# Cross-attention phases: reordered software pipeline, layer-norm halves interleaved across tiles, and a separate residual load for the second layer

A Trainium2 kernel in raw Bass, reviewed for correctness before it was run.

## The reference

~~~python
import numpy as np
import jax
import jax.numpy as jnp
def _softmax(x, axis=-1):
    return jax.nn.softmax(x, axis=axis)
def _gelu(x):
    return jax.nn.gelu(x, approximate=True)
def _silu(x):
    return jax.nn.silu(x)
def _sigmoid(x):
    return jax.nn.sigmoid(x)
def _layernorm(x, axis=-1, eps=1e-05):
    m = jnp.mean(x, axis=axis, keepdims=True)
    v = jnp.var(x, axis=axis, keepdims=True)
    return (x - m) / jnp.sqrt(v + eps)
def _scatter_add(tgt, idx, src, axis=0):
    return tgt.at[idx].add(src)
def _segment_sum(src, seg, n):
    return jax.ops.segment_sum(src, seg, n)
kernel_name = 'mk_xattn_seq_d2_seqx_r2_835238'
def setup_inputs(seed: int=0):
    np.random.seed(seed)
    _w = jnp.asarray
    def _rec_inputs():
        import jax
        import jax.numpy as jnp
        _rk = jax.random.key(seed)
        x = -1.394e-06 + 0.9999 * jax.random.normal(jax.random.fold_in(_rk, 1), (2, 2048, 512), jnp.float32)
        _lenS = 2048 - jax.random.randint(jax.random.fold_in(_rk, 7), (2,), 0, max(1, 2048 // 4) + 1, jnp.int32)
        _lenS2 = 77 - jax.random.randint(jax.random.fold_in(_rk, 8), (2,), 0, max(1, 77 // 4) + 1, jnp.int32)
        _ctx_1024P = jax.random.normal(jax.random.fold_in(_rk, 11), (2, 16, 512), jnp.float32)
        _ctx_1024c = jax.random.dirichlet(jax.random.fold_in(_rk, 511), 0.3 * jnp.ones((16,), jnp.float32), (2, 77))
        _ctx_1024t = jnp.einsum('bsk,bkd->bsd', _ctx_1024c, _ctx_1024P)
        _ctx_1024t = _ctx_1024t * jax.lax.rsqrt(jnp.mean(jnp.square(_ctx_1024t)) + 1e-12) * 0.953939
        ctx_1024 = 0.000241658 + 0.999772 * (_ctx_1024t + 0.3 * jax.random.normal(jax.random.fold_in(_rk, 611), (2, 77, 512), jnp.float32))
        return (x, ctx_1024)
    x, ctx_1024 = _rec_inputs()
    def _L0_xattn_setup():
        import jax, jax.numpy as jnp
        import numpy as np
        D = 512
        H = 16
        DF = 4 * D
        LQ, LKV, B = (1024, 2048, 2)
        EPS = 1e-05
        def _ln(x, g, b):
            mu = jnp.mean(x, axis=-1, keepdims=True)
            var = jnp.mean(jnp.square(x - mu), axis=-1, keepdims=True)
            return (x - mu) * jax.lax.rsqrt(var + EPS) * g + b
        def _mha(q, k, v, wq, wk, wv, wo):
            q = q @ wq.T
            k = k @ wk.T
            v = v @ wv.T
            b, lq, _ = q.shape
            lv = v.shape[1]
            qh = q.reshape(b, lq, H, -1).transpose(0, 2, 1, 3)
            kh = k.reshape(b, lv, H, -1).transpose(0, 2, 1, 3)
            vh = v.reshape(b, lv, H, -1).transpose(0, 2, 1, 3)
            dh = qh.shape[-1]
            scores = jnp.einsum('bhqd,bhkd->bhqk', qh, kh) / jnp.sqrt(jnp.float32(dh))
            attn = jax.nn.softmax(scores, axis=-1)
            o = jnp.einsum('bhqk,bhkd->bhqd', attn, vh)
            o = o.transpose(0, 2, 1, 3).reshape(b, lq, -1)
            return o @ wo.T
        key = jax.random.key(seed)
        kid = [0]
        def nrm(shape, s=1.0):
            kid[0] += 1
            return jax.random.normal(jax.random.fold_in(key, kid[0]), shape, dtype=jnp.float32) * s
        inp = {'q': nrm((B, LQ, D)), 'k': nrm((B, LKV, D)), 'v': nrm((B, LKV, D)), 'sa_wq': nrm((D, D), 0.02), 'sa_wk': nrm((D, D), 0.02), 'sa_wv': nrm((D, D), 0.02), 'sa_wo': nrm((D, D), 0.02), 'ca_wq': nrm((D, D), 0.02), 'ca_wk': nrm((D, D), 0.02), 'ca_wv': nrm((D, D), 0.02), 'ca_wo': nrm((D, D), 0.02), 'g_sa': jnp.ones((D,), jnp.float32), 'b_sa': jnp.zeros((D,), jnp.float32), 'g_qca': jnp.ones((D,), jnp.float32), 'b_qca': jnp.zeros((D,), jnp.float32), 'g_kca': jnp.ones((D,), jnp.float32), 'b_kca': jnp.zeros((D,), jnp.float32), 'g_vca': jnp.ones((D,), jnp.float32), 'b_vca': jnp.zeros((D,), jnp.float32), 'g_out': jnp.ones((D,), jnp.float32), 'b_out': jnp.zeros((D,), jnp.float32), 'ffn_w1': nrm((DF, D), 0.02), 'ffn_b1': jnp.zeros((DF,), jnp.float32), 'ffn_w2': nrm((D, DF), 0.02), 'ffn_b2': jnp.zeros((D,), jnp.float32)}
        return inp
    _L0_xattn_all = _L0_xattn_setup()
    _L0_xattn_in = {k: v for k, v in _L0_xattn_all.items() if k in ('sa_wq', 'sa_wk', 'sa_wv', 'sa_wo', 'ca_wq', 'ca_wk', 'ca_wv', 'ca_wo', 'g_sa', 'b_sa', 'g_qca', 'b_qca', 'g_kca', 'b_kca', 'g_vca', 'b_vca', 'g_out', 'b_out', 'ffn_w1', 'ffn_b1', 'ffn_w2', 'ffn_b2')}
    del _L0_xattn_all
    def _L1_xattn_setup():
        import jax, jax.numpy as jnp
        import numpy as np
        D_MODEL = 512
        N_HEADS = 16
        D_K = D_MODEL // N_HEADS
        LN_EPS = 1e-05
        def _attention(query, key_value, W_qkv, b_qkv, W_o, b_o, ln_gamma, ln_beta):
            B, Sq, _ = query.shape
            Skv = key_value.shape[1]
            Wq, Wk, Wv = (W_qkv[:D_MODEL], W_qkv[D_MODEL:2 * D_MODEL], W_qkv[2 * D_MODEL:])
            bq, bk, bv = (b_qkv[:D_MODEL], b_qkv[D_MODEL:2 * D_MODEL], b_qkv[2 * D_MODEL:])
            Q = (query @ Wq.T + bq).reshape(B, Sq, N_HEADS, D_K).transpose(0, 2, 1, 3)
            K = (key_value @ Wk.T + bk).reshape(B, Skv, N_HEADS, D_K).transpose(0, 2, 1, 3)
            V = (key_value @ Wv.T + bv).reshape(B, Skv, N_HEADS, D_K).transpose(0, 2, 1, 3)
            scores = jnp.einsum('bhqd,bhkd->bhqk', Q.astype(jnp.float32), K.astype(jnp.float32))
            scores = scores / np.sqrt(D_K)
            attn = jax.nn.softmax(scores, axis=-1)
            context = jnp.einsum('bhqk,bhkd->bhqd', attn, V.astype(jnp.float32)).astype(query.dtype)
            context = context.transpose(0, 2, 1, 3).reshape(B, Sq, D_MODEL)
            output = context @ W_o.T + b_o
            x = output + query
            mu = jnp.mean(x, axis=-1, keepdims=True)
            var = jnp.mean(jnp.square(x - mu), axis=-1, keepdims=True)
            return (x - mu) / jnp.sqrt(var + LN_EPS) * ln_gamma + ln_beta
        key = jax.random.key(seed)
        ks = jax.random.split(key, 8)
        B, Sq, Skv = (2, 1024, 1024)
        scale = 1.0 / np.sqrt(D_MODEL)
        return {'query': jax.random.normal(ks[0], (B, Sq, D_MODEL), dtype=jnp.float32), 'key_value': jax.random.normal(ks[1], (B, Skv, D_MODEL), dtype=jnp.float32), 'W_qkv': jax.random.normal(ks[2], (3 * D_MODEL, D_MODEL), dtype=jnp.float32) * scale, 'b_qkv': jax.random.normal(ks[3], (3 * D_MODEL,), dtype=jnp.float32) * 0.01, 'W_o': jax.random.normal(ks[4], (D_MODEL, D_MODEL), dtype=jnp.float32) * scale, 'b_o': jax.random.normal(ks[5], (D_MODEL,), dtype=jnp.float32) * 0.01, 'ln_gamma': jnp.ones((D_MODEL,), dtype=jnp.float32), 'ln_beta': jnp.zeros((D_MODEL,), dtype=jnp.float32)}
    _L1_xattn_all = _L1_xattn_setup()
    _L1_xattn_in = {k: v for k, v in _L1_xattn_all.items() if k in ('W_qkv', 'b_qkv', 'W_o', 'b_o', 'ln_gamma', 'ln_beta')}
    del _L1_xattn_all
    return {'x': x, 'ctx_1024': ctx_1024, 'L0_xattn_sa_wq': _L0_xattn_in['sa_wq'], 'L0_xattn_sa_wk': _L0_xattn_in['sa_wk'], 'L0_xattn_sa_wv': _L0_xattn_in['sa_wv'], 'L0_xattn_sa_wo': _L0_xattn_in['sa_wo'], 'L0_xattn_ca_wq': _L0_xattn_in['ca_wq'], 'L0_xattn_ca_wk': _L0_xattn_in['ca_wk'], 'L0_xattn_ca_wv': _L0_xattn_in['ca_wv'], 'L0_xattn_ca_wo': _L0_xattn_in['ca_wo'], 'L0_xattn_g_sa': _L0_xattn_in['g_sa'], 'L0_xattn_b_sa': _L0_xattn_in['b_sa'], 'L0_xattn_g_qca': _L0_xattn_in['g_qca'], 'L0_xattn_b_qca': _L0_xattn_in['b_qca'], 'L0_xattn_g_kca': _L0_xattn_in['g_kca'], 'L0_xattn_b_kca': _L0_xattn_in['b_kca'], 'L0_xattn_g_vca': _L0_xattn_in['g_vca'], 'L0_xattn_b_vca': _L0_xattn_in['b_vca'], 'L0_xattn_g_out': _L0_xattn_in['g_out'], 'L0_xattn_b_out': _L0_xattn_in['b_out'], 'L0_xattn_ffn_w1': _L0_xattn_in['ffn_w1'], 'L0_xattn_ffn_b1': _L0_xattn_in['ffn_b1'], 'L0_xattn_ffn_w2': _L0_xattn_in['ffn_w2'], 'L0_xattn_ffn_b2': _L0_xattn_in['ffn_b2'], 'L1_xattn_W_qkv': _L1_xattn_in['W_qkv'], 'L1_xattn_b_qkv': _L1_xattn_in['b_qkv'], 'L1_xattn_W_o': _L1_xattn_in['W_o'], 'L1_xattn_b_o': _L1_xattn_in['b_o'], 'L1_xattn_ln_gamma': _L1_xattn_in['ln_gamma'], 'L1_xattn_ln_beta': _L1_xattn_in['ln_beta']}
def reference(x, ctx_1024, L0_xattn_sa_wq, L0_xattn_sa_wk, L0_xattn_sa_wv, L0_xattn_sa_wo, L0_xattn_ca_wq, L0_xattn_ca_wk, L0_xattn_ca_wv, L0_xattn_ca_wo, L0_xattn_g_sa, L0_xattn_b_sa, L0_xattn_g_qca, L0_xattn_b_qca, L0_xattn_g_kca, L0_xattn_b_kca, L0_xattn_g_vca, L0_xattn_b_vca, L0_xattn_g_out, L0_xattn_b_out, L0_xattn_ffn_w1, L0_xattn_ffn_b1, L0_xattn_ffn_w2, L0_xattn_ffn_b2, L1_xattn_W_qkv, L1_xattn_b_qkv, L1_xattn_W_o, L1_xattn_b_o, L1_xattn_ln_gamma, L1_xattn_ln_beta):
    import jax
    import jax.numpy as jnp
    def _L0_xattn_ref(q, k, v, sa_wq, sa_wk, sa_wv, sa_wo, ca_wq, ca_wk, ca_wv, ca_wo, g_sa, b_sa, g_qca, b_qca, g_kca, b_kca, g_vca, b_vca, g_out, b_out, ffn_w1, ffn_b1, ffn_w2, ffn_b2):
        import jax, jax.numpy as jnp
        import numpy as np
        D = 512
        H = 16
        DF = 4 * D
        LQ, LKV, B = (1024, 2048, 2)
        EPS = 1e-05
        def _ln(x, g, b):
            mu = jnp.mean(x, axis=-1, keepdims=True)
            var = jnp.mean(jnp.square(x - mu), axis=-1, keepdims=True)
            return (x - mu) * jax.lax.rsqrt(var + EPS) * g + b
        def _mha(q, k, v, wq, wk, wv, wo):
            q = q @ wq.T
            k = k @ wk.T
            v = v @ wv.T
            b, lq, _ = q.shape
            lv = v.shape[1]
            qh = q.reshape(b, lq, H, -1).transpose(0, 2, 1, 3)
            kh = k.reshape(b, lv, H, -1).transpose(0, 2, 1, 3)
            vh = v.reshape(b, lv, H, -1).transpose(0, 2, 1, 3)
            dh = qh.shape[-1]
            scores = jnp.einsum('bhqd,bhkd->bhqk', qh, kh) / jnp.sqrt(jnp.float32(dh))
            attn = jax.nn.softmax(scores, axis=-1)
            o = jnp.einsum('bhqk,bhkd->bhqd', attn, vh)
            o = o.transpose(0, 2, 1, 3).reshape(b, lq, -1)
            return o @ wo.T
        q = _ln(q, g_sa, b_sa)
        q = q + _mha(q, q, q, sa_wq, sa_wk, sa_wv, sa_wo)
        q = _ln(q, g_qca, b_qca)
        k = _ln(k, g_kca, b_kca)
        v = _ln(v, g_vca, b_vca)
        q = q[..., :D] + _mha(q, k, v, ca_wq, ca_wk, ca_wv, ca_wo)
        h = _ln(q, g_out, b_out)
        h = jax.nn.relu(h @ ffn_w1.T + ffn_b1) @ ffn_w2.T + ffn_b2
        return q + h
    def _L1_xattn_ref(query, key_value, W_qkv, b_qkv, W_o, b_o, ln_gamma, ln_beta):
        import jax, jax.numpy as jnp
        import numpy as np
        D_MODEL = 512
        N_HEADS = 16
        D_K = D_MODEL // N_HEADS
        LN_EPS = 1e-05
        def _attention(query, key_value, W_qkv, b_qkv, W_o, b_o, ln_gamma, ln_beta):
            B, Sq, _ = query.shape
            Skv = key_value.shape[1]
            Wq, Wk, Wv = (W_qkv[:D_MODEL], W_qkv[D_MODEL:2 * D_MODEL], W_qkv[2 * D_MODEL:])
            bq, bk, bv = (b_qkv[:D_MODEL], b_qkv[D_MODEL:2 * D_MODEL], b_qkv[2 * D_MODEL:])
            Q = (query @ Wq.T + bq).reshape(B, Sq, N_HEADS, D_K).transpose(0, 2, 1, 3)
            K = (key_value @ Wk.T + bk).reshape(B, Skv, N_HEADS, D_K).transpose(0, 2, 1, 3)
            V = (key_value @ Wv.T + bv).reshape(B, Skv, N_HEADS, D_K).transpose(0, 2, 1, 3)
            scores = jnp.einsum('bhqd,bhkd->bhqk', Q.astype(jnp.float32), K.astype(jnp.float32))
            scores = scores / np.sqrt(D_K)
            attn = jax.nn.softmax(scores, axis=-1)
            context = jnp.einsum('bhqk,bhkd->bhqd', attn, V.astype(jnp.float32)).astype(query.dtype)
            context = context.transpose(0, 2, 1, 3).reshape(B, Sq, D_MODEL)
            output = context @ W_o.T + b_o
            x = output + query
            mu = jnp.mean(x, axis=-1, keepdims=True)
            var = jnp.mean(jnp.square(x - mu), axis=-1, keepdims=True)
            return (x - mu) / jnp.sqrt(var + LN_EPS) * ln_gamma + ln_beta
        return _attention(query, key_value, W_qkv, b_qkv, W_o, b_o, ln_gamma, ln_beta)
    x = _L0_xattn_ref(x, ctx_1024, ctx_1024, L0_xattn_sa_wq, L0_xattn_sa_wk, L0_xattn_sa_wv, L0_xattn_sa_wo, L0_xattn_ca_wq, L0_xattn_ca_wk, L0_xattn_ca_wv, L0_xattn_ca_wo, L0_xattn_g_sa, L0_xattn_b_sa, L0_xattn_g_qca, L0_xattn_b_qca, L0_xattn_g_kca, L0_xattn_b_kca, L0_xattn_g_vca, L0_xattn_b_vca, L0_xattn_g_out, L0_xattn_b_out, L0_xattn_ffn_w1, L0_xattn_ffn_b1, L0_xattn_ffn_w2, L0_xattn_ffn_b2)
    x = _L1_xattn_ref(x, ctx_1024, L1_xattn_W_qkv, L1_xattn_b_qkv, L1_xattn_W_o, L1_xattn_b_o, L1_xattn_ln_gamma, L1_xattn_ln_beta)
    return x
_drawn_inputs = setup_inputs
def setup_inputs(seed=0):
    import zlib
    import numpy as np
    out = dict(_drawn_inputs(seed))
    spreads = {'L0_xattn_g_sa': (1.0, 0.2),
     'L0_xattn_b_sa': (0.0, 0.1),
     'L0_xattn_g_qca': (1.0, 0.2),
     'L0_xattn_b_qca': (0.0, 0.1),
     'L0_xattn_g_kca': (1.0, 0.6),
     'L0_xattn_b_kca': (0.0, 0.8),
     'L0_xattn_g_vca': (1.0, 0.6),
     'L0_xattn_b_vca': (0.0, 0.487),
     'L0_xattn_g_out': (1.0, 0.2),
     'L0_xattn_b_out': (0.0, 0.34),
     'L0_xattn_ffn_b1': (0.0, 0.1),
     'L0_xattn_ffn_b2': (0.0, 0.1),
     'L1_xattn_ln_gamma': (1.0, 0.2),
     'L1_xattn_ln_beta': (0.0, 0.1)}
    factors = {'L0_xattn_sa_wq': 8.0,
     'L0_xattn_sa_wk': 8.0,
     'L0_xattn_sa_wv': 3.554,
     'L0_xattn_sa_wo': 3.233,
     'L0_xattn_ca_wq': 7.374,
     'L0_xattn_ca_wk': 7.362,
     'L1_xattn_b_qkv': 7.078,
     'L1_xattn_b_o': 6.817}
    for name, (base, spread) in spreads.items():
        noise = np.random.default_rng([zlib.crc32(name.encode()), seed]).standard_normal(out[name].shape)
        drawn = base * np.exp(spread * noise) if base else spread * noise
        out[name] = jnp.asarray(drawn.astype(out[name].dtype))
    for name, factor in factors.items():
        out[name] = (out[name] * factor).astype(out[name].dtype)
    return out
~~~

## The kernel before

This version passed the check below.

Parts that the change does not touch are left out, as marked.

~~~python
from contextlib import ExitStack
import concourse.bass as bass
from concourse import mybir
F32 = mybir.dt.float32
F32R = mybir.dt.float32r
ALU = mybir.AluOpType
ACT = mybir.ActivationFunctionType
AX = mybir.AxisListType
P = 128
BATCH, SEQ, D = 2, 2048, 512
CTX = 77
HEADS, DH = 16, 32
DFF = 4 * D
KC = D // P
GROUP = P // DH
CHUNK = 512
TILES = CHUNK // P
CHUNKS = SEQ // CHUNK
KT = SEQ // P
BANKS = 8
EPS = 1e-5
SCALE = float(DH) ** -0.5
STREAMS = range(BATCH)
class Tally:
    def __init__(self, sem, per, credit=False, ahead=0):
        self.sem, self.per, self.start = sem, per, per if credit else ahead
        self.given = per - ahead if credit else 0
    def at(self, it, k):
        return it * self.per + (k + self.start)
class Chain:
# ... lines 31 to 35 left out
    def settle(self, alone=None):
        value = self.tally.at(self.it, self.n)
        if alone:
            alone.wait(self.eng, self.tally.sem, value)
        else:
            self.eng.wait_ge(self.tally.sem, value)
    def end(self):
        assert self.n == self.tally.per, (self.n, self.tally.per)
class Alone:
    def __init__(self, sem):
        self.sem = sem
    def wait(self, eng, sem, value):
        eng.wait_ge(sem, value)
        eng.sem_inc(self.sem, 1)
# ... lines 50 to 73 left out
LN_STEPS = 3 * TILES
def make_constants(nc, ctx):
    ident = ctx.enter_context(nc.sbuf_tensor("ident", [P, P], F32))
    ones = ctx.enter_context(nc.sbuf_tensor("ones", [P, DH], F32))
    minus_half = ctx.enter_context(nc.sbuf_tensor("minus_half", [P, TILES], F32))
    made = ctx.enter_context(nc.semaphore("constants_made"))
# ... lines 80 to 89 left out
    sp_alone = Alone(ctx.enter_context(nc.semaphore("sync_waits")))
    dve_alone = Alone(ctx.enter_context(nc.semaphore("vector_waits")))
    return ident, ones, minus_half, sp_alone, dve_alone
def split_weights(nc, name, jobs, raw):
    with ExitStack() as ctx:
        loaded = [ctx.enter_context(nc.semaphore(f"{name}_w_loaded{i}")) for i in range(2)]
        hi_made = ctx.enter_context(nc.semaphore(f"{name}_w_hi"))
        lo_made = ctx.enter_context(nc.semaphore(f"{name}_w_lo"))
# ... lines 98 to 110 left out
        def _(dve):
# ... lines 112 to 114 left out
            dve.wait_ge(lo_made, len(jobs))
def rows_of(a, t=TILES):
    return a.rearrange("(t p) n -> p t n", p=P)
def load_broadcast(eng, dst, src, sem):
    return eng.dma_start(dst, src.rearrange("(a n) -> a n", a=1).to_broadcast(list(dst.shape))).then_inc(sem, 16)
def project_qkv(nc, const, x, wq, wk, wv, gain_d, bias_d, scratch):
    ident, ones, minus_half, sp_alone, dve_alone = const
    xn_d, q_hi_d, q_lo_d, k_hi_d, k_lo_d, v_d = scratch
    with ExitStack() as ctx:
        def sb(name, shape, dt=F32):
            return ctx.enter_context(nc.sbuf_tensor("a_" + name, shape, dt))
        def tally(name, per, credit=False):
            return Tally(ctx.enter_context(nc.semaphore("a_" + name)), per, credit)
# ... lines 128 to 136 left out
        psum = ctx.enter_context(nc.psum_tensor("a_psum", [P, BANKS, 512], F32))
# ... lines 138 to 143 left out
        PER_STREAM = 4 * 4
        params = ctx.enter_context(nc.semaphore("a_params"))
# ... lines 146 to 160 left out
        def _(act):
# ... lines 162 to 165 left out
            with act.Fori(0, CHUNKS) as it:
                for s in STREAMS:
                    act.wait_ge(normed[s].sem, normed[s].at(it, 0))
                    act.dma_start(xin[s][:], rows_of(x[bass.ds(it * CHUNK + s * SEQ, CHUNK), :])).then_inc(loaded[s].sem, 16)
                for s in STREAMS:
                    for j in range(12):
# ... lines 172 to 186 left out
        def _(dve):
            dve.sem_inc(emptied.sem, emptied.per)
            dve.wait_ge(params, 32)
            with dve.Fori(0, CHUNKS) as it:
                chain = Chain(dve, steps, it)
                for s in STREAMS:
                    dve.wait_ge(loaded[s].sem, loaded[s].at(it, 16))
                    dve.wait_ge(stored[s]["xn"].sem, stored[s]["xn"].at(it, 0))
                    x_, y_ = xin[s], xn[s]
                    for t in range(TILES):
# ... lines 197 to 211 left out
                    for j in range(PER_STREAM):
# ... lines 213 to 222 left out
                        else:
                            if c == 0:
                                dve.wait_ge(stored[s]["v"].sem, stored[s]["v"].at(it, 0))
                            dve.wait_ge(filled.sem, filled.at(it, e + 1))
                            dve.tensor_copy(vst[s][:, c, :], psum[:, ring.bank(e), :]).then_inc(emptied.sem, 1)
# ... lines 228 to 253 left out
        def _(sp):
# ... lines 255 to 257 left out
            with sp.Fori(0, CHUNKS) as it:
                for s in STREAMS:
                    tokens = bass.ds(it * CHUNK + s * SEQ, CHUNK)
                    sp_alone.wait(sp, normed[s].sem, normed[s].at(it, 1))
                    sp.dma_start(rows_of(xn_d[tokens, :]), xn[s][:]).then_inc(stored[s]["xn"].sem, 16)
                    for part, (n, hi_d, lo_d) in enumerate((("q", q_hi_d, q_lo_d), ("k", k_hi_d, k_lo_d))):
                        sp_alone.wait(sp, emptied.sem, emptied.at(it, event(s, 4 * part + 8)))
                        for d, buf in zip((hi_d, lo_d), stage[s][n]):
                            sp.dma_start(d[:, tokens].rearrange("(c p) n -> p c n", p=P),
                                         buf[:].bitcast(F32)).then_inc(stored[s][n].sem, 16)
                    sp_alone.wait(sp, emptied.sem, emptied.at(it, event(s, 16)))
                    sp.dma_start(rows_of(v_d[tokens, :]), vst[s][:]).then_inc(stored[s]["v"].sem, 16)
            for s in STREAMS:
                for n in ("xn", "q", "k", "v"):
                    sp_alone.wait(sp, stored[s][n].sem, stored[s][n].at(CHUNKS, 0))
def self_attention(nc, const, scratch, oT_d):
    ident, ones, minus_half, sp_alone, dve_alone = const
    xn_d, q_hi_d, q_lo_d, k_hi_d, k_lo_d, v_d = scratch
    STACK = 3 * DH
    ROWS = STACK + 2
    STEPS = BATCH * CHUNKS
    GROUPS = HEADS // GROUP
    QBUF, PBUF = 4, 4
    UNITS = TILES * GROUP * CHUNKS
    ALL_UNITS = UNITS + 1
    UB, SB = 3, 3
    UNIT_BANKS, SCORE_BANKS, O_BANK, L_BANK = 0, UB, UB + SB, UB + SB + 1
    DIRECT = (2, 5, 8, 11, 14)
    ADDED = [kt for kt in range(KT) if kt not in DIRECT]
    ADDS = len(ADDED) - 1
    NO_UNITS, TURN_AT = 2, 12
    SLOTS = [4 * (kt != NO_UNITS) + (kt - 1 in DIRECT) for kt in range(KT)]
    EARLY = ALL_UNITS - sum(SLOTS[:TURN_AT + 1])
    assert sum(SLOTS) == ALL_UNITS
    SUMS_AT = sum(SLOTS[:NO_UNITS]) - 1
    with ExitStack() as ctx:
        def sb(name, shape, dt=F32):
            return ctx.enter_context(nc.sbuf_tensor("b_" + name, shape, dt))
        def tally(name, per, credit=False):
            return Tally(ctx.enter_context(nc.semaphore("b_" + name)), per, credit)
# ... lines 298 to 308 left out
        psum = ctx.enter_context(nc.psum_tensor("b_psum", [P, BANKS, 512], F32))
# ... lines 310 to 326 left out
        ones_made = ctx.enter_context(nc.semaphore("b_ones_made"))
        block = ctx.enter_context(nc.Block())
        def tokens(q):
            return (q // CHUNKS) * SEQ + (q % CHUNKS) * CHUNK
        def units_of(q, last_group):
# ... lines 332 to 360 left out
        def _(sp):
# ... lines 362 to 376 left out
            def send_rows(it, q):
                sp_alone.wait(sp, rows_made.sem, rows_made.at(it, q + 1))
                for n, row in enumerate((row_hi[q % 2], row_lo[q % 2])):
                    sp.dma_start(qst[q % QBUF][STACK + n:STACK + n + 1].bitcast(F32),
                                 row[:].bitcast(F32)).then_inc(rows_loaded[q % QBUF].sem, 16)
            def store_o(it, q):
                sp_alone.wait(sp, o_made.sem, o_made.at(it, q + 1))
                sp.dma_start(oT_d[bass.ds(it * P, P), tokens(q):tokens(q) + CHUNK], o_sb[q % 2][:]).then_inc(
                    o_stored[q % 2].sem, 16)
            def body(it, last):
                for q in range(STEPS):
                    if q == 0:
                        sp_alone.wait(sp, pv_done.sem, pv_done.at(it, 0))
                        load_k(it, 1)
                    if q == CHUNKS and not last:
                        sp_alone.wait(sp, pv_done.sem, pv_done.at(it, CHUNKS * KT))
                        load_k(it + 1, 0)
                    if q + 2 < STEPS or not last:
                        sp_alone.wait(sp, pv_done.sem, pv_done.at(it, (q - 1) * KT))
                        load_q(*((it, q + 2) if q + 2 < STEPS else (it + 1, q + 2 - STEPS)))
                    if q >= 1:
# ... lines 398 to 410 left out
            for i in range(2):
                sp_alone.wait(sp, o_stored[i].sem, o_stored[i].at(GROUPS, 0))
        @block.tensor
        def _(pe):
# ... lines 415 to 433 left out
            def body(it, last_group):
# ... lines 435 to 459 left out
                sum_added(it, STEPS - 1)
            def scores(it, q, kt, h):
                n = (q * KT + kt) * GROUP + h
                pe.wait_ge(exped.sem, exped.at(it, n - SB + 1))
                pe.matmul(psum[:, SCORE_BANKS + n % SB, :], kst[q // CHUNKS][:, h, kt * P:(kt + 1) * P],
                          qst[q % QBUF][:, h, :], start=True, stop=True).then_inc(scored.sem, 1)
            def pv(it, q, kt, units):
                b, n = q // CHUNKS, q * KT + kt
                if kt == 0:
# ... lines 469 to 563 left out
def context_keys(nc, const, name, ctx_d, wk_d, wv_d, norms, biases, kblk, values):
    ident, ones, minus_half, sp_alone, dve_alone = const
    with ExitStack() as ctx:
        def sb(n, shape, dt=F32):
            return ctx.enter_context(nc.sbuf_tensor(f"{name}_{n}", shape, dt))
        def sem(n):
            return ctx.enter_context(nc.semaphore(f"{name}_{n}"))
# ... lines 571 to 579 left out
        psum = ctx.enter_context(nc.psum_tensor(f"{name}_psum", [P, BANKS, 512], F32))
        loaded, zeroed, veps_made, rstd_made = sem("loaded"), sem("zeroed"), sem("veps_made"), sem("rstd_made")
        steps, normed, filled, emptied = sem("vector_steps"), sem("normed"), sem("filled"), sem("emptied")
        LOADS = 3 + (4 if norms else 0) + (2 if biases else 0)
# ... lines 584 to 662 left out
                                     start=(k == 0), stop=(k == KC - 1))
                last.then_inc(filled, 1)
            for b in range(BATCH):
                for k in range(KC):
                    last = pe.matmul(psum[0:CTX, KC + b, :], xT[1][:, k, b * CTX:(b + 1) * CTX], w[1][:, k, :],
                                     start=(k == 0), stop=(k == KC - 1))
                last.then_inc(filled, 1)
def attention_order(first):
    tiles = BATCH * TILES
    places = {}
    def put(slot, place, steps):
        places.setdefault((slot, place), []).extend(steps)
    def steps(kind, ahead, s, which):
        return [(kind, ahead, s, j) for j in which]
    def projected(ahead, s, t):
        return [("out0", ahead, s, t), ("n1", ahead, s, t), ("n2", ahead, s, t)]
    if first:
        for ahead, s, out0, turn, q in ((0, 1, 0, 2, (3, 3)), (1, 0, 5, 7, (8, 9))):
            for t in range(TILES):
                put(out0 + t // 2, t % 2, projected(ahead, s, t))
            for half in range(2):
                put(turn, half, steps("turn", ahead, s, (2 * half, 2 * half + 1)))
                place = half if q[0] == q[1] else 0
                put(q[half], place, steps("q", ahead, s, (2 * half, 2 * half + 1)))
        put(4, 1, [("split", 1, 0, 0)])
        put(9, 1, [("split", 1, 1, 0)])
    else:
        for ahead, s, turn, q in ((0, 1, 1, (2, 3)), (1, 0, 8, (9, 10))):
            for half in range(2):
                put(turn, half, steps("turn", ahead, s, (2 * half, 2 * half + 1)))
                put(q[half], 1, steps("q", ahead, s, (2 * half, 2 * half + 1)))
    order = []
    for i in range(tiles + 3):
        def at(kind, tile, groups=(0,)):
            return [(kind, tile, g) for g in groups] if 0 <= tile < tiles else []
        if not first and i in (2, 2 + TILES):
            order.append(("residual", (i - 2) // TILES, 0))
        order += at("scores", i) + at("soft", i - 1) + at("pT", i - 2, (0, 1)) + places.get((i, 0), [])
        order += at("pT", i - 2, (2, 3)) + at("exp", i) + at("out", i - 3) + places.get((i, 1), [])
        order += at("pv", i - 2)
    return order
def cross_attention(nc, const, name, first, x_d, out_d, oT_d, wo0_d, wq_d, wo_d, vectors, q_bias_d, kblk, values):
    ident, ones, minus_half, sp_alone, dve_alone = const
    GW = GROUP * CTX
    N = BATCH * TILES
    with ExitStack() as ctx:
        def sb(n, shape, dt=F32):
            return ctx.enter_context(nc.sbuf_tensor(f"{name}_{n}", shape, dt))
        def tally(n, per, credit=False):
            return Tally(ctx.enter_context(nc.semaphore(f"{name}_{n}")), per, credit)
        weights = ([("wo0", wo0_d)] if first else []) + [("wq", wq_d), ("wo", wo_d)]
        w = {n: (sb(n + "_hi", [P, KC, D], F32R), sb(n + "_lo", [P, KC, D], F32R)) for n, _ in weights}
        vec = [sb(f"vec{i}", [P, D]) for i in range(len(vectors))]
        q_bias = None if first else sb("q_bias", [P, KC])
        oT = sb("oT", [P, KC, CHUNK]) if first else None
        xin = sb("xin", [P, TILES, D]) if first else None
        x = [sb(f"x{s}", [P, TILES, D]) for s in STREAMS]
        xT = [[sb(f"xT{p}{s}", [P, KC, CHUNK], F32R) for p in ("hi", "lo")] for s in STREAMS]
        qT = [sb(f"qT{s}", [P, KC, CHUNK]) for s in STREAMS]
        probs = [sb(f"probs{i}", [P, HEADS, CTX]) for i in range(3)]
        pT = sb("pT", [CTX, HEADS, P])
        o2T = [[sb(f"o2T{p}{i}", [P, KC, P], F32R) for p in ("hi", "lo")] for i in range(2)]
        y = [sb(f"y{s}", [P, TILES, D]) for s in STREAMS]
# ... lines 726 to 729 left out
        psum = ctx.enter_context(nc.psum_tensor(f"{name}_psum", [P, BANKS, 512], F32))
        RING = 2
        PREP_BANKS, ATT_BANKS, S_BANK = 0, RING, 2 * RING
        split_weights(nc, name, [(d.rearrange("(c p) n -> p c n", p=P), w[n][0][:], w[n][1][:]) for n, d in weights], qT)
        order = attention_order(first)
        prep = [(kind, s, j) for s in STREAMS for kind in (("out0",) if first else ()) + ("turn", "q")
                for j in range(4)]
        att = [e for e in order if e[0] in ("pT", "out", "pv")]
        prep_readers = "".join({"out0": "D", "turn": "D", "q": "A"}[e[0]] for e in prep)
        att_readers = "".join({"out": "D", "pv": "D", "pT": "A"}[e[0]] for e in att)
        prep_filled, att_filled = tally("prep_filled", len(prep)), tally("att_filled", len(att))
        prep_read = {r: tally(f"prep_read_{r}", prep_readers.count(r), True) for r in "DA"}
        att_read = {r: tally(f"att_read_{r}", att_readers.count(r), True) for r in "DA"}
        prep_ring, att_ring = Ring(RING, prep_readers, prep_read), Ring(RING, att_readers, att_read)
        turn_hi, pv_hi = tally("turn_hi", BATCH * KC), tally("pv_hi", N)
        def was_read(it, e):
            events, readers, read = (prep, prep_readers, prep_read) if e in prep else (att, att_readers, att_read)
            n = events.index(e)
            return read[readers[n]].sem, read[readers[n]].at(it, readers[:n + 1].count(readers[n]))
        if first:
            oT_loaded, xin_loaded = tally("oT_loaded", 16 * BATCH), tally("xin_loaded", 16 * BATCH)
            oT_hi, oT_lo = tally("oT_hi", BATCH), tally("oT_lo", BATCH)
            prep_steps = tally("prep_steps", 3 * N)
        else:
            x_loaded = [tally(f"x_loaded{s}", 16) for s in STREAMS]
            residual = tally("residual", BATCH)
        veps_made, rstd_made, normed = tally("veps_made", N), tally("rstd_made", N), tally("normed", N)
        scores_filled = tally("scores_filled", N)
        scores_emptied = tally("scores_emptied", N, True)
        exped, inverted, probs_made = tally("exped", N), tally("inverted", N), tally("probs_made", N)
        att_steps = tally("att_steps", (2 if first else 5) * N)
        stored = [tally(f"stored{s}", 16, True) for s in STREAMS]
        params = ctx.enter_context(nc.semaphore(f"{name}_params"))
        N_PARAMS = len(vectors) + (0 if first else 1)
        block = ctx.enter_context(nc.Block())
        PREPARING = ("split", "out0", "turn", "q")
        start = [("split", 0, s, 0) for s in STREAMS] if first else []
        for kind in ("out0",) if first else ():
            for t in range(TILES):
                start += [("out0", 0, 0, t), ("n1", 0, 0, t), ("n2", 0, 0, t)]
        start += [(kind, 0, 0, j) for kind in ("turn", "q") for j in range(KC)]
        def is_prep(e):
            return e[0] in PREPARING or (first and e[0] in ("n1", "n2"))
        def run(eng, prepare, attend):
            for kind, _, s, j in start:
                prepare(0, kind, s, j)
            def body(it, last):
                for e in order:
                    if is_prep(e):
                        kind, ahead, s, j = e
                        if not (last and ahead):
                            prepare(it + 1 if ahead else it, kind, s, j)
                    else:
                        attend(it, *e)
            with eng.Fori(0, CHUNKS - 1) as it:
                body(it, False)
            body(CHUNKS - 1, True)
        @block.sync
        def _(sp):
            for s in STREAMS:
                sp.sem_inc(stored[s].sem, stored[s].per)
            for v, d in zip(vec, vectors):
                load_broadcast(sp, v[:], d, params)
            if not first:
                sp.dma_start(q_bias[:], q_bias_d).then_inc(params, 16)
            def tokens(it, s):
                return bass.ds(it * CHUNK + s * SEQ, CHUNK)
            def load_oT(it, s, wait=True):
                if wait:
                    sp_alone.wait(sp, oT_lo.sem, oT_lo.at(it, s))
                sp.dma_start(oT[:], oT_d[:, tokens(it, s)].rearrange("(c p) n -> p c n", p=P)).then_inc(oT_loaded.sem, 16)
            def load_xin(it, s, wait=True):
                if wait:
                    sp_alone.wait(sp, *was_read(it - 1 + s, ("out0", 1 - s, TILES - 1)))
                sp.dma_start(xin[:], rows_of(x_d[tokens(it, s), :])).then_inc(xin_loaded.sem, 16)
            def load_x(it, s, wait=True):
                if wait:
                    sp_alone.wait(sp, *was_read(it - 1, ("turn", s, KC - 1)))
                    sp_alone.wait(sp, residual.sem, residual.at(it - 1, s + 1))
                sp.dma_start(x[s][:], rows_of(x_d[tokens(it, s), :])).then_inc(x_loaded[s].sem, 16)
            def store(it, s):
                if first:
                    sp_alone.wait(sp, *was_read(it, ("out", s * TILES + TILES - 1, 0)))
                else:
                    sp_alone.wait(sp, normed.sem, normed.at(it, (s + 1) * TILES))
                sp.dma_start(rows_of(out_d[tokens(it, s), :]), y[s][:]).then_inc(stored[s].sem, 16)
            def body(it, last):
                if first and not last:
                    load_oT(it + 1, 0)
                    load_xin(it + 1, 0)
                    load_oT(it + 1, 1)
                if not first and not last:
                    load_x(it + 1, 0)
                store(it, 0)
                if not last:
                    load_xin(it + 1, 1) if first else load_x(it + 1, 1)
                store(it, 1)
            for s in STREAMS:
                if first:
                    load_oT(0, s, s > 0)
                    load_xin(0, s, s > 0)
                else:
                    load_x(0, s, False)
            with sp.Fori(0, CHUNKS - 1) as it:
                body(it, False)
            body(CHUNKS - 1, True)
            for s in STREAMS:
                sp_alone.wait(sp, stored[s].sem, stored[s].at(CHUNKS, 0))
        @block.gpsimd
        def _(pool):
            def inverse_root(it, n, t):
                pool.wait_ge(veps_made.sem, veps_made.at(it, n + 1))
                pool.tensor_tensor(rstd[:, t:t + 1], veps[:, t:t + 1], minus_half[:, 0:1], ALU.pow).then_inc(
                    rstd_made.sem, 1)
            def prepare(it, kind, s, j):
                if kind == "n1":
                    inverse_root(it, s * TILES + j, j)
            def attend(it, kind, i, g):
                if kind == "soft":
                    pool.wait_ge(inverted.sem, inverted.at(it, i + 1))
                    pool.tensor_tensor(probs[i % 3][:], probs[i % 3][:],
                                       row_inv[i % 2][:].unsqueeze(2).to_broadcast([P, HEADS, CTX]),
                                       ALU.mult).then_inc(probs_made.sem, 1)
                elif kind == "residual":
                    pool.wait_ge(x_loaded[i].sem, x_loaded[i].at(it, 16))
                    pool.wait_ge(stored[i].sem, stored[i].at(it, 0))
                    pool.tensor_tensor(y[i][:], x[i][:], vec[2][:].unsqueeze(1).to_broadcast([P, TILES, D]),
                                       ALU.add).then_inc(residual.sem, 1)
                elif kind == "out" and not first:
                    inverse_root(it, i, i % TILES)
            if not first:
                pool.wait_ge(params, 16 * N_PARAMS)
            run(pool, prepare, attend)
        @block.tensor
        def _(pe):
            def prepare(it, kind, s, j):
                if kind not in ("out0", "turn", "q"):
                    return
                n = prep.index((kind, s, j))
                bank = psum[:, PREP_BANKS + prep_ring.bank(n), :]
                if j == 0:
                    if kind == "out0":
                        pe.wait_ge(oT_lo.sem, oT_lo.at(it, s + 1))
                    elif kind == "q":
                        pe.wait_ge(*was_read(it, ("turn", s, KC - 1)))
                    elif first:
                        pe.wait_ge(normed.sem, normed.at(it, (s + 1) * TILES))
                    else:
                        pe.wait_ge(x_loaded[s].sem, x_loaded[s].at(it, 16))
                pe.wait_ge(*prep_ring.free(it, n))
                if kind == "out0":
                    last = split_product(pe, bank, [
                        ((xT[s][0][:, k, j * P:(j + 1) * P], xT[s][1][:, k, j * P:(j + 1) * P]),
                         (w["wo0"][0][:, k, :], w["wo0"][1][:, k, :])) for k in range(KC)])
                elif kind == "turn":
                    last = transposes(pe, bank, x[s], j, ident[:])
                else:
# ... lines 887 to 890 left out
            def attend(it, kind, i, g):
                s, t = divmod(i, TILES)
                if kind == "scores":
                    if t == 0:
                        pe.wait_ge(*was_read(it, ("q", s, KC - 1)))
# ... lines 896 to 899 left out
                    last.then_inc(scores_filled.sem, 1)
                if kind not in ("pT", "out", "pv"):
                    return
                n = att.index((kind, i, g))
# ... lines 904 to 910 left out
                elif kind == "pv":
                    pe.wait_ge(*was_read(it, ("pT", i, KC - 1)))
                    for c in range(KC):
                        for h in range(GROUP):
# ... lines 915 to 917 left out
                else:
                    pe.wait_ge(*was_read(it, ("pv", i, 0)))
                    hi, lo = o2T[i % 2]
                    last = split_product(pe, bank, [
# ... lines 922 to 962 left out
        def _(dve):
# ... lines 964 to 966 left out
            def norm_begin(chain, a, t):
# ... lines 968 to 972 left out
                chain.link(dve.scalar_tensor_tensor(a, a, mv[:, t, 0:1], vec[0][:], ALU.subtract, ALU.mult))
            def norm_end(chain, it, n, a, t):
                chain.settle()
                dve.wait_ge(rstd_made.sem, rstd_made.at(it, n + 1))
                dve.scalar_tensor_tensor(a, a, rstd[:, t:t + 1], vec[1][:], ALU.mult, ALU.add).then_inc(normed.sem, 1)
            def prepare(it, kind, s, j):
                tile = x[s][:, j, :]
# ... lines 980 to 982 left out
                elif kind in ("n1", "n2"):
                    chain = Chain(dve, prep_steps, it)
                    chain.n = 3 * (s * TILES + j) + (3 if kind == "n2" else 0)
                    if kind == "n1":
                        dve.wait_ge(*was_read(it, ("out0", s, j)))
                        norm_begin(chain, tile, j)
                    else:
# ... lines 990 to 994 left out
                if kind == "out0":
# ... lines 996 to 998 left out
                    dve.wait_ge(prep_filled.sem, prep_filled.at(it, n + 1))
                    dve.tensor_tensor(tile, bank, xin[:, j, :], ALU.add).then_inc(prep_read["D"].sem, 1)
                else:
                    dve.wait_ge(turn_hi.sem, turn_hi.at(it, s * KC + j + 1))
# ... lines 1003 to 1005 left out
            def attend(it, kind, i, g):
                s, t = divmod(i, TILES)
                if kind == "scores" and i == 0:
                    chains["att"] = Chain(dve, att_steps, it)
                chain = chains.get("att")
                if kind == "scores":
                    dve.wait_ge(scores_filled.sem, scores_filled.at(it, i + 1))
                    scores = psum[:, S_BANK:S_BANK + KC, 0:GW].rearrange("p g (h n) -> p g h n", h=GROUP)
                    by_head = row_max[:].rearrange("p (g h) -> p g h", g=KC)
                    chain.link(dve.tensor_reduce(by_head, scores, AX.X, ALU.max))
                    chain.settle()
                    dve.tensor_tensor(probs[i % 3][:].rearrange("p (g h) n -> p g h n", g=KC), scores,
                                      by_head.unsqueeze(3).to_broadcast([P, KC, GROUP, CTX]),
                                      ALU.subtract).then_inc(scores_emptied.sem, 1)
                elif kind == "soft":
                    dve.wait_ge(exped.sem, exped.at(it, i + 1))
                    chain.link(dve.tensor_reduce(row_sum[i % 2][:], probs[i % 3][:], AX.X, ALU.add))
                    chain.settle()
                    dve.reciprocal(row_inv[i % 2][:], row_sum[i % 2][:]).then_inc(inverted.sem, 1)
                elif kind == "pv":
                    n = att.index((kind, i, g))
                    dve.wait_ge(pv_hi.sem, pv_hi.at(it, i + 1))
                    hi, lo = (a[:].rearrange("p c n -> p (c n)") for a in o2T[i % 2])
                    dve.tensor_tensor(lo, psum[:, ATT_BANKS + att_ring.bank(n), :], hi.bitcast(F32),
                                      ALU.subtract).then_inc(att_read["D"].sem, 1)
                elif kind == "out":
                    n, tile = att.index((kind, i, g)), y[s][:, t, :]
                    if t == 0:
                        if first:
                            dve.wait_ge(stored[s].sem, stored[s].at(it, 0))
                        else:
                            dve.wait_ge(residual.sem, residual.at(it, s + 1))
                    dve.wait_ge(att_filled.sem, att_filled.at(it, n + 1))
                    dve.tensor_tensor(tile, psum[:, ATT_BANKS + att_ring.bank(n), :], x[s][:, t, :] if first else tile,
                                      ALU.add).then_inc(att_read["D"].sem, 1)
                    if not first:
                        dve.wait_ge(*was_read(it, (kind, i, g)))
                        norm_begin(chain, tile, t)
                        norm_end(chain, it, i, tile, t)
                    if i == N - 1:
                        chain.end()
            run(dve, prepare, attend)
def mlp(nc, const, x_d, out_d, w1_d, w2_d, b1_d, b2_d, gain_d, bias_d):
    ident, ones, minus_half, sp_alone, dve_alone = const
    PART = 2
    PARTS = DFF // P // PART
    RING, ACC = 4, 4
    SLOTS = range(2)
    N = BATCH * CHUNKS // 2
    with ExitStack() as ctx:
        def sb(n, shape, dt=F32):
            return ctx.enter_context(nc.sbuf_tensor(f"m_{n}", shape, dt))
        def tally(n, per, credit=False, ahead=0):
            return Tally(ctx.enter_context(nc.semaphore(f"m_{n}")), per, credit, ahead)
        w1 = [sb(f"w1_{p}", [P, KC, DFF], F32R) for p in ("hi", "lo")]
        w2 = [sb(f"w2_{p}", [P, DFF // P, D], F32R) for p in ("hi", "lo")]
        gain, bias, b2 = sb("gain", [P, D]), sb("bias", [P, D]), sb("b2", [P, D])
# ... lines 1063 to 1070 left out
        psum = ctx.enter_context(nc.psum_tensor("m_psum", [P, BANKS, 512], F32))
# ... lines 1072 to 1077 left out
        MADE = PARTS * PART
        EVENTS = MADE + KC
        d_emptied = tally("vector_emptied", 2 * KC, True, KC)
        a_emptied = tally("scalar_emptied", 2 * MADE, True)
        ring = Ring(RING, ("A" * MADE + "D" * KC) * 2, {"D": d_emptied, "A": a_emptied})
        filled = tally("filled", 2 * EVENTS, ahead=KC)
        hi_made = tally("hT_hi_made", 2 * KC, ahead=KC)
        hidden_made = tally("hidden_made", 2 * MADE, True)
        split = tally("hidden_hi_made", 2 * MADE)
        part_used = tally("part_used", 2 * PARTS, True)
        out_emptied = tally("out_emptied", 2 * TILES, True)
        loaded = [tally(f"loaded{s}", 16) for s in SLOTS]
        stored = [tally(f"stored{s}", 16, True) for s in SLOTS]
        steps = tally("vector_steps", 2 * LN_STEPS, ahead=LN_STEPS)
        veps_made, rstd_made = tally("veps_made", 2, ahead=1), tally("rstd_made", 2, ahead=1)
        h_made = tally("h_made", 2, ahead=1)
        x_read = tally("x_read", 2, ahead=1)
        b2_added = tally("b2_added", 2, ahead=1)
        params = ctx.enter_context(nc.semaphore("m_params"))
# ... lines 1097 to 1100 left out
        def _(sp):
# ... lines 1102 to 1106 left out
            def load(it, s):
                sp_alone.wait(sp, stored[s].sem, stored[s].at(it, 0))
                sp.dma_start(x[s][:], rows_of(x_d[bass.ds(it * (2 * CHUNK) + s * CHUNK, CHUNK), :])).then_inc(
                    loaded[s].sem, 16)
            def body(it, last):
                for s in SLOTS:
                    if s == 0:
                        load(it, 1)
                    elif not last:
                        load(it + 1, 0)
                    sp_alone.wait(sp, out_emptied.sem, out_emptied.at(it, (s + 1) * TILES))
                    sp.dma_start(rows_of(out_d[bass.ds(it * (2 * CHUNK) + s * CHUNK, CHUNK), :]), x[s][:]).then_inc(
                        stored[s].sem, 16)
            load(0, 0)
# ... lines 1121 to 1123 left out
            for s in SLOTS:
                sp_alone.wait(sp, stored[s].sem, stored[s].at(N, 0))
        @block.gpsimd
        def _(pool):
# ... lines 1128 to 1140 left out
        def _(pe):
            def turn(it, s, j0):
                pe.wait_ge(h_made.sem, h_made.at(it, s + 1))
                for c in range(KC):
# ... lines 1145 to 1184 left out
        def _(act):
            act.sem_inc(a_emptied.sem, a_emptied.given)
            act.wait_ge(params, 64)
            def turn(it, s, j0):
                for c in range(KC):
                    act.wait_ge(filled.sem, filled.at(it, j0 + c + 1))
# ... lines 1191 to 1206 left out
        def _(dve):
# ... lines 1208 to 1210 left out
            def norm(it, s, k, chain):
# ... lines 1212 to 1229 left out
                last.then_inc(h_made.sem, 1)
            def turn(it, s, j0):
                for c in range(KC):
                    dve.wait_ge(hi_made.sem, hi_made.at(it, s * KC + c + 1))
                    dve.tensor_tensor(hT[1][:, c, :], psum[:, ring.bank(j0 + c), :], hT[0][:, c, :].bitcast(F32),
                                      ALU.subtract).then_inc(d_emptied.sem, 1)
            def body(it, last):
                chain = Chain(dve, steps, it)
                for s in SLOTS:
                    for j in range(MADE):
# ... lines 1240 to 1244 left out
                        hi, lo = (a[:, m, :] for a in hidden[part % 2])
                        dve.tensor_copy(hi, relu[j % 2][:]).then_inc(split.sem, 1)
                        dve.wait_ge(split.sem, split.at(it, n + 1))
                        dve.tensor_tensor(lo, relu[j % 2][:], hi.bitcast(F32), ALU.subtract).then_inc(hidden_made.sem, 1)
                    if s == 0 or not last:
# ... lines 1250 to 1260 left out
def two_layers(nc, t, out):
    x, context = t["x"], t["ctx_1024"]
    with ExitStack() as ctx:
        def dram(name, shape):
            return nc.dram_tensor(name, shape, F32, kind="Internal").ap()
# ... lines 1266 to 1273 left out
        with ExitStack() as held:
            kblk = held.enter_context(nc.sbuf_tensor("kblk0", [P, BATCH, KC, GROUP * CTX], F32))
            values = held.enter_context(nc.sbuf_tensor("values0", [CTX, BATCH, D], F32))
# ... lines 1277 to 1281 left out
        with ExitStack() as held:
            kblk = held.enter_context(nc.sbuf_tensor("kblk1", [P, BATCH, KC, GROUP * CTX], F32))
            values = held.enter_context(nc.sbuf_tensor("values1", [CTX, BATCH, D], F32))
# ... lines 1285 to 1287 left out
def kernel(**inputs):
# ... lines 1289 to 1316 left out
    handles = {n: nc.dram_tensor(n, a.shape, mybir.dt.from_np(a.dtype), kind="ExternalInput").ap()
               for n, a in arrays.items()}
    out = nc.dram_tensor("out", [BATCH * SEQ, D], F32, kind="ExternalOutput").ap()
# ... lines 1320 to 1323 left out
~~~

## The change

The change spreads the preparation work of both cross-attention phases more evenly over the slots of a trip. In the first layer, projection tiles 0 and 1 of stream 1 run one trip ahead, and in the slots the closing half of the norm (`n2`) of tiles 0 to 2 follows the next tile's `out0`, so the Pool engine's inverse root is hidden there. In the second layer, `n2` becomes its own event one slot after `out`. The residual is loaded straight into `y`, so `x` can be refilled as soon as its transposes have been read.

~~~diff
--- before.py
+++ after.py
@@ -674,33 +674,42 @@
         places.setdefault((slot, place), []).extend(steps)
     def steps(kind, ahead, s, which):
         return [(kind, ahead, s, j) for j in which]
     def projected(ahead, s, t):
-        return [("out0", ahead, s, t), ("n1", ahead, s, t), ("n2", ahead, s, t)]
+        return [("out0", ahead, s, t)] + ([("n2", ahead, s, t - 1)] if t else []) + [("n1", ahead, s, t)]
     if first:
-        for ahead, s, out0, turn, q in ((0, 1, 0, 2, (3, 3)), (1, 0, 5, 7, (8, 9))):
-            for t in range(TILES):
-                put(out0 + t // 2, t % 2, projected(ahead, s, t))
-            for half in range(2):
-                put(turn, half, steps("turn", ahead, s, (2 * half, 2 * half + 1)))
-                place = half if q[0] == q[1] else 0
-                put(q[half], place, steps("q", ahead, s, (2 * half, 2 * half + 1)))
+        put(10, 0, projected(1, 1, 0))
+        put(10, 1, projected(1, 1, 1))
+        put(0, 1, projected(0, 1, 2))
+        put(1, 1, projected(0, 1, 3) + [("n2", 0, 1, 3)])
+        put(2, 0, steps("turn", 0, 1, (0, 1)))
+        put(2, 1, steps("turn", 0, 1, (2, 3)))
+        put(3, 0, steps("q", 0, 1, (0, 1)))
+        put(3, 1, steps("q", 0, 1, (2, 3)))
         put(4, 1, [("split", 1, 0, 0)])
-        put(9, 1, [("split", 1, 1, 0)])
+        put(5, 0, projected(1, 0, 0))
+        put(5, 1, projected(1, 0, 1))
+        put(6, 0, projected(1, 0, 2))
+        put(6, 1, projected(1, 0, 3) + [("split", 1, 1, 0), ("n2", 1, 0, 3)])
+        put(7, 0, steps("turn", 1, 0, (0, 1)))
+        put(7, 1, steps("turn", 1, 0, (2, 3)))
+        put(8, 0, steps("q", 1, 0, (0, 1)))
+        put(9, 0, steps("q", 1, 0, (2, 3)))
     else:
-        for ahead, s, turn, q in ((0, 1, 1, (2, 3)), (1, 0, 8, (9, 10))):
-            for half in range(2):
-                put(turn, half, steps("turn", ahead, s, (2 * half, 2 * half + 1)))
-                put(q[half], 1, steps("q", ahead, s, (2 * half, 2 * half + 1)))
+        for ahead, s, turn, q in ((0, 1, 0, (0, 1, 2, 3)), (1, 0, 4, (5, 6, 8, 9))):
+            put(turn, 0, steps("turn", ahead, s, (0, 1)))
+            put(turn, 1, steps("turn", ahead, s, (2, 3)))
+            for c in range(KC):
+                put(q[c], 1, steps("q", ahead, s, (c,)))
     order = []
-    for i in range(tiles + 3):
+    for i in range(tiles + 4):
         def at(kind, tile, groups=(0,)):
             return [(kind, tile, g) for g in groups] if 0 <= tile < tiles else []
         if not first and i in (2, 2 + TILES):
             order.append(("residual", (i - 2) // TILES, 0))
-        order += at("scores", i) + at("soft", i - 1) + at("pT", i - 2, (0, 1)) + places.get((i, 0), [])
-        order += at("pT", i - 2, (2, 3)) + at("exp", i) + at("out", i - 3) + places.get((i, 1), [])
-        order += at("pv", i - 2)
+        order += at("scores", i) + at("soft", i - 1) + ([] if first else at("n2", i - 4))
+        order += at("pT", i - 2, (0, 1)) + at("out", i - 3) + at("pT", i - 2, (2,)) + places.get((i, 0), [])
+        order += at("pT", i - 2, (3,)) + places.get((i, 1), []) + at("pv", i - 2) + at("exp", i)
     return order
 def cross_attention(nc, const, name, first, x_d, out_d, oT_d, wo0_d, wq_d, wo_d, vectors, q_bias_d, kblk, values):
     ident, ones, minus_half, sp_alone, dve_alone = const
     GW = GROUP * CTX
@@ -751,8 +760,9 @@
             oT_hi, oT_lo = tally("oT_hi", BATCH), tally("oT_lo", BATCH)
             prep_steps = tally("prep_steps", 3 * N)
         else:
             x_loaded = [tally(f"x_loaded{s}", 16) for s in STREAMS]
+            y_loaded = [tally(f"y_loaded{s}", 16) for s in STREAMS]
             residual = tally("residual", BATCH)
         veps_made, rstd_made, normed = tally("veps_made", N), tally("rstd_made", N), tally("normed", N)
         scores_filled = tally("scores_filled", N)
         scores_emptied = tally("scores_emptied", N, True)
@@ -763,12 +773,14 @@
         N_PARAMS = len(vectors) + (0 if first else 1)
         block = ctx.enter_context(nc.Block())
         PREPARING = ("split", "out0", "turn", "q")
         start = [("split", 0, s, 0) for s in STREAMS] if first else []
-        for kind in ("out0",) if first else ():
+        if first:
             for t in range(TILES):
                 start += [("out0", 0, 0, t), ("n1", 0, 0, t), ("n2", 0, 0, t)]
         start += [(kind, 0, 0, j) for kind in ("turn", "q") for j in range(KC)]
+        if first:
+            start += [("out0", 0, 1, 0), ("n1", 0, 1, 0), ("out0", 0, 1, 1), ("n2", 0, 1, 0), ("n1", 0, 1, 1)]
         def is_prep(e):
             return e[0] in PREPARING or (first and e[0] in ("n1", "n2"))
         def run(eng, prepare, attend):
             for kind, _, s, j in start:
@@ -804,10 +816,12 @@
                 sp.dma_start(xin[:], rows_of(x_d[tokens(it, s), :])).then_inc(xin_loaded.sem, 16)
             def load_x(it, s, wait=True):
                 if wait:
                     sp_alone.wait(sp, *was_read(it - 1, ("turn", s, KC - 1)))
-                    sp_alone.wait(sp, residual.sem, residual.at(it - 1, s + 1))
                 sp.dma_start(x[s][:], rows_of(x_d[tokens(it, s), :])).then_inc(x_loaded[s].sem, 16)
+            def load_y(it, s):
+                sp_alone.wait(sp, stored[s].sem, stored[s].at(it, 0))
+                sp.dma_start(y[s][:], rows_of(x_d[tokens(it, s), :])).then_inc(y_loaded[s].sem, 16)
             def store(it, s):
                 if first:
                     sp_alone.wait(sp, *was_read(it, ("out", s * TILES + TILES - 1, 0)))
                 else:
@@ -819,18 +833,24 @@
                     load_xin(it + 1, 0)
                     load_oT(it + 1, 1)
                 if not first and not last:
                     load_x(it + 1, 0)
+                    load_x(it + 1, 1)
                 store(it, 0)
                 if not last:
-                    load_xin(it + 1, 1) if first else load_x(it + 1, 1)
+                    load_xin(it + 1, 1) if first else load_y(it + 1, 0)
                 store(it, 1)
+                if not first and not last:
+                    load_y(it + 1, 1)
             for s in STREAMS:
                 if first:
                     load_oT(0, s, s > 0)
                     load_xin(0, s, s > 0)
                 else:
                     load_x(0, s, False)
+            if not first:
+                for s in STREAMS:
+                    load_y(0, s)
             with sp.Fori(0, CHUNKS - 1) as it:
                 body(it, False)
             body(CHUNKS - 1, True)
             for s in STREAMS:
@@ -850,11 +870,10 @@
                     pool.tensor_tensor(probs[i % 3][:], probs[i % 3][:],
                                        row_inv[i % 2][:].unsqueeze(2).to_broadcast([P, HEADS, CTX]),
                                        ALU.mult).then_inc(probs_made.sem, 1)
                 elif kind == "residual":
-                    pool.wait_ge(x_loaded[i].sem, x_loaded[i].at(it, 16))
-                    pool.wait_ge(stored[i].sem, stored[i].at(it, 0))
-                    pool.tensor_tensor(y[i][:], x[i][:], vec[2][:].unsqueeze(1).to_broadcast([P, TILES, D]),
+                    pool.wait_ge(y_loaded[i].sem, y_loaded[i].at(it, 16))
+                    pool.tensor_tensor(y[i][:], y[i][:], vec[2][:].unsqueeze(1).to_broadcast([P, TILES, D]),
                                        ALU.add).then_inc(residual.sem, 1)
                 elif kind == "out" and not first:
                     inverse_root(it, i, i % TILES)
             if not first:
@@ -1040,11 +1059,12 @@
                                       ALU.add).then_inc(att_read["D"].sem, 1)
                     if not first:
                         dve.wait_ge(*was_read(it, (kind, i, g)))
                         norm_begin(chain, tile, t)
-                        norm_end(chain, it, i, tile, t)
                     if i == N - 1:
                         chain.end()
+                elif kind == "n2":
+                    norm_end(chain, it, i, y[s][:, t, :], t)
             run(dve, prepare, attend)
 def mlp(nc, const, x_d, out_d, w1_d, w2_d, b1_d, b2_d, gain_d, bias_d):
     ident, ones, minus_half, sp_alone, dve_alone = const
     PART = 2
~~~

## The check

The check is the build for the chip, then a run in the instruction-level simulator with its race detector on. The run must end, and the outputs must be finite and agree with the reference within bounds. The ways it can end:

A. it passes
B. a data race: two accesses to the same memory (SBUF, PSUM or DRAM) that nothing orders, a PSUM bank conflict among them
C. a semaphore race: a wait that different increments can meet, or an increment or clear that is not ordered with a wait and can change what the wait sees
D. deadlock or hang: instructions wait on each other for ever, whether the build finds the cycle, the simulator stops, or the run times out
E. NaN or inf turns up in an output or on the way
F. wrong values: finite, but they differ from the reference by more than the check allows
G. a read of memory that was never written or still holds another tile's data, or an access out of bounds
H. the build refuses the kernel: no space, an operand or instruction that the hardware rules do not allow, or a check of the builder such as low-precision accumulation
I. the chip stops the program with an error

## The review, before the run

All engines but Sync walk one `order` list. A deadlock among them therefore needs an event that depends on a later one, and a race needs a reuse that no earlier event covers.

**Preparation ring (2 banks, 24 events in layer 0).** `prep` fixes the order s0 out0, turn, q, then s1. `start` runs events 0–13. A trip then runs out0 s1 2 (slot 0) and 3 (slot 1), turn (2), q (3). It continues with the next trip's s0 out0 (5–6), turn (7), q (8, 9), then s1 out0 0 and 1 (10). This is still `prep` order, so `prep_filled` and `prep_read` keep their meaning. The last trip skips exactly the `ahead` events. Layer 1 also keeps turn before q and s1 before the next s0.

**`x[s]` in layer 0.** `out` reads it and the next `out0` overwrites it, both on the Vector engine. Stream 1 tiles 0 and 1 are written in slot 10, after out(7) in that slot; their readers were out(4) and out(5). Stream 0 tile 3 is written at (6,1), and out(3) comes earlier in slot 6. Safe, since `out0` first waits on `was_read` of that `out`.

**`xT[1]`.** `split(1,1,0)` moves from slot 9 to slot 6. Its last reader is q of s1 in slot 3, whose result the Scalar engine has already taken. The four `out0` read it in slots 10, 10, 0 and 1; turn overwrites it in slot 2. Safe.

**`xin` and `oT`.** `load_xin(it + 1, 1)` waits for out0 s0 3 (slot 6) and follows `store(it, 0)`, which needs out(3), also slot 6. Its user is in slot 10. `load_oT(it + 1, 1)` waits for the slot 4 split and feeds slot 6. In `start`, out0 s1 comes after all of out0 s0, so `load_xin(0, 1)` can proceed. No cycle.

**Layer 0 norm counts.** n2(t-1) waits for 3·(4s+t-1)+3 steps. n1(t) has not begun, so that is the exact count. Column t of `veps` and `rstd` is reused only after the `n2` that waited on `rstd_made`. `normed` reaches 8 in slot 1, before turn in slot 2.

**Layer 1 norm counts.** Each tile links 1+1+3 steps, so `chain.end()` at out(7) sees 40 = 5·8. n2(7) runs in slot 11, which `tiles + 4` supplies. Its settle waits for 40 in the same trip. n2(i) precedes out(i+1), so the norm temporaries keep their order, and the settle covers the in-place write of `y`.

**Attention ring.** A full slot is now pT0, pT1, out, pT2, pT3, pv. Readers and banks are rebuilt from `order`; each event waits on the one two places earlier. pT3 now waits for the Vector engine to read `out`, which precedes it there too. `o2T` alternates, and out(i-4) precedes pv(i-2). `probs` has three buffers, and pT(i-2) in slot i precedes scores(i+1). Moving `exp` to the end of the slot still puts it before soft(i).

**`y[s]` in layer 1.** `load_y` waits on `stored[s].at(it, 0)` = 16·(it+1): the credit plus `it` finished stores. The order is DMA, `y_loaded`, Pool add in place, `residual`, Vector, `normed`, store, `stored`, next load. For it = 0 the credit is given by the same Sync engine first. There are four loads per stream for four trips, with one in flight per semaphore.

**`x[s]` in layer 1.** Pool no longer reads it, so dropping the `residual` wait is right. `was_read(it - 1, ("turn", s, KC - 1))` covers every transpose. The s1 load waits for slot 0, the s0 load for the previous trip's slot 4. Neither blocks `store`.

**Numerics, shapes, space.** y = x + b_o and the norm are unchanged. Only two semaphores are added; no tile grows.

Least trust: the new `("n2", i, 0)` event reaching `attend` on the Scalar engine, whose body is not shown. That body already has to ignore `soft`, `out` and `residual`, so ignoring one more kind is likely. Next is the first layer's lead across the loop's back edge, which the counts above close.

A 0.88, B 0.04, C 0.02, D 0.03, E 0.00, F 0.01, G 0.01, H 0.01, I 0.00

Forecast: A.

## The result

The version passed the check.

## Which parts matter

Each of these was run through the same check:

- the change without its part at lines 678 to 695 (from `return [("out0", ahead, s, t), ("n1", ahead, s, t), ("n2", ahead, s, t`) of the kernel before: failed with a data race ("PsumBankConflict: PSUM bank conflict (core 0): PE WRITE(d_psum) and the earlier DVE READ(d_psum) both use PSUM bank 0, partitions 0-31, and nothing orders them: the earlier instruction is DVE instruction #2548 and engine PE is only synchronized with DVE instructions through #2547. Two engines may not access one 2048-byte PSUM bank within the same 32-partition quadrant at the same time, reads included and whether or not their bytes overlap (here partitions 0-127 on DVE and 0-127 on PE): the bank is one single-ported RAM per partition and the hardware does")
- the change without its part at lines 854 to 1047 (from `pool.wait_ge(x_loaded[i].sem, x_loaded[i].at(it, 16))`) of the kernel before: failed with a data race ("RaceCondition: Single-core race (core 0) / READ(g_x0) without proper synchronization with prior op WRITE(g_x0) that updates g_x_loaded0 to 32, but this READ only waited on g_x_loaded0 >= 16. The prior op is SDMA packets on HWDGE queue of SP (qSPDynamicHW) engines 0,1,2,3,4,5,6,7,8,9,10,11,12,13,14,15 (#354 on engine 0). / Prior Instruction I-24042 :  SP DMACopy out=[dt.float32@g_x0_set:[[2048, 128], [512, 4], [1, 512]], R64[SP_bcreg0_lo:SP_bcreg0_hi]] in=[dt.float32@mlp_scratch_set:R[SP_tmp_24040][[512, 128], [65536, 4], [1, 512]], R64[SP_bcreg0_lo:SP_bc")

## Why

The change holds because the reuses that moved earlier are still ordered by a semaphore count, and because the parts that had to move together did. The two runs with a part left out decide two of these places.

**The preamble and the slot table.** `start` now also issues `("out0", 0, 1, 0)` and `("out0", 0, 1, 1)`, which are events 12 and 13 of `prep`. The new table runs only tiles 2 and 3 of stream 1 in slots 0 and 1, then tiles 0 and 1 of the next trip in slot 10. Each event thus runs once per trip number, in `prep` order, and the counts asked for by `prep_ring.free(it, n)` keep their meaning.

The run without lines 678 to 695 kept the new `start` with the old table, and it failed with "PE WRITE(d_psum) and the earlier DVE READ(d_psum) both use PSUM bank 0". By reading, the old table would run events 12 and 13 again in trip 0, with free-counts that are already met. The tensor engine could then write a bank whose last result the Vector engine was still reading. The printed one-instruction gap, "#2548" against "#2547", fits that. That `d_psum` is the first cross-attention phase is inferred: `g_x0` belongs to the phase that loads from the MLP's scratch.

**`x[s]` in the second layer.** `load_x` lost `residual.at(it - 1, s + 1)`. What remains is `was_read(it - 1, ("turn", s, KC - 1))`, which covers the transposes. That is enough only because Pool now works on `y[i][:], y[i][:]`.

The run without lines 854 to 1047 put Pool's read of `x` back while keeping the shorter wait. It failed on `READ(g_x0)`, which "only waited on g_x_loaded0 >= 16", against the write that brings the count to 32. The sums name the trips: `x_loaded` has 16 per load, so 32 is the load for trip 1, and a wait for 16 belongs to trip 0. In that version `load_x(1, 0)` waits only for the stream 0 turns of trip 0, which `start` issues, while Pool's residual comes in slot 2.

**`y[s]` in the second layer.** `load_y` waits on `stored[s].at(it, 0)`, that is 16·(it+1): the credit and `it` finished stores. Then come `y_loaded`, the Pool add, `residual`, the Vector add and norm, `normed`, and the store.

**The split norm.** In layer 0, `n2` of tile t-1 runs before `n1` of tile t, so its count of 3·(4s+t-1)+3 steps is what has been issued. In layer 1 a tile makes five steps; `att_steps` has 5·8 = 40, and `n2` of tile 7 needs slot 11, which `range(tiles + 4)` gives. With `tiles + 3`, that `n2` would never be issued, and the last trip's `store(it, 1)` would wait for a `normed` count that does not come (not run alone).

**The attention ring.** A full slot is pT 0, pT 1, out, pT 2, pT 3, pv on two banks. Readers and banks are rebuilt from `order`, so moving `out` changes the counts with it. A trip has 48 such events, an even number, so banks line up from trip to trip.

**What is not settled.** Each left-out part bundled several edits, and the first failure hid any later one. Neither run isolates the `n2` split, the moved `exp`, the earlier `split` or `load_y`'s wait. The `Ring` class and the Scalar engine's `attend` are in lines left out, so those places rest on the pass and on reading.

## On a chip

The pass shows the ordering and values in the simulator; whether the new slots shorten the run is shown by nothing here. The Trainium skill's page "PSUM — Partial Sum Buffer" says the chip does not arbitrate a bank conflict but raises an error and may return wrong data, so the bank order must hold by semaphores, as the detector checked. No run on a chip is shown.

## The review in hindsight

The forecast was right. The deciding step was to replay `start` and the table as one sequence ("`start` runs events 0–13") and to check each removed wait against its last reader: "Pool no longer reads it, so dropping the `residual` wait is right." Both left-out runs failed at these two seams, one with a PSUM bank conflict and one with a race on `g_x0`.

One gap is real though harmless. For `x[s]` in layer 0 the review says of tiles 0 and 1 "their readers were out(4) and out(5)". The tensor engine also reads those tiles in the transposes of slot 2. What orders them before slot 10 is that the Vector engine's own `turn` step waits on `turn_hi` before it goes on to the later `out0`. The review should have listed that reader.

The place named for least trust, the Scalar engine meeting the new `n2` kind, could not be closed from the lines printed, and the small doubt left there was fair.

## What to carry to other kernels

When a software pipeline gains a longer lead, replay the preamble and the loop's order as one sequence: an event issued twice under one number can find its ring count already met, which is how the failure of the run that kept the new `start` with the old table reads. When a wait before a reload is removed, list every reader of that buffer on every engine and check that each is gone or covered by a wait that remains. The second run shows that restoring one reader is enough for a race.
